# A change to a kernel

A Trainium2 kernel in raw Bass. Each change is traced through the code before it is run; then its result is given, and at the end why.

## The inputs

The reference program's inputs, by name, type and shape:

~~~text
r_bottom_output: float32 [2048, 128]
ids: int32 [2048, 26]
tbl_0: float32 [1250, 128]
tbl_1: float32 [1250, 128]
tbl_2: float32 [125000, 128]
tbl_3: float32 [12500, 128]
tbl_4: float32 [12500, 128]
tbl_5: float32 [12500, 128]
tbl_6: float32 [1000, 128]
tbl_7: float32 [12500, 128]
tbl_8: float32 [1250, 128]
tbl_9: float32 [12500, 128]
tbl_10: float32 [1000, 128]
tbl_11: float32 [12500, 128]
tbl_12: float32 [1000, 128]
tbl_13: float32 [12500, 128]
tbl_14: float32 [1000, 128]
tbl_15: float32 [1250, 128]
tbl_16: float32 [1000, 128]
tbl_17: float32 [1000, 128]
tbl_18: float32 [1000, 128]
tbl_19: float32 [1000, 128]
tbl_20: float32 [1250, 128]
tbl_21: float32 [1250, 128]
tbl_22: float32 [1000, 128]
tbl_23: float32 [12500, 128]
tbl_24: float32 [1250, 128]
tbl_25: float32 [1250, 128]
W_top1: float32 [479, 512]
b_top1: float32 [512]
W_top2: float32 [512, 256]
b_top2: float32 [256]
W_top3: float32 [256, 1]
~~~

## The kernel

This version passes the check below.

~~~python
from contextlib import ExitStack
import concourse.bass as bass
from concourse import mybir
LOOKED_UP = 8
def choose_tables(rows):
    small = sorted(sorted(range(len(rows)), key=lambda t: (rows[t], t))[:LOOKED_UP])
    return [t for t in range(len(rows)) if t not in small], small
def pack_groups(places):
    wanted = {7: 24, 5: 18}
    groups, start = [], 0
    for k in range(places // 3):
        height = min(wanted.get(k, 3 * k + 2), places - 1)
        groups.append((start, height, [j for j in range(3 * k, 3 * k + 3) if j > 0]))
        start += height
    return groups
def pair_order(places, features):
    def row(i, j):
        a, b = sorted((features[i], features[j]))
        return a * places - a * (a + 1) // 2 + b - a - 1
    order = []
    for _, _, cols in pack_groups(places):
        for i in range(cols[-1]):
            order += [row(i, j) for j in cols if j > i]
    return order
def dlrm_tower(nc, bottom, ids, id_rows, tables, small_tables, w1, w1_bottom, b1, w2, b2, w3, y_out):
    f32, f32r, i32 = mybir.dt.float32, mybir.dt.float32r, mybir.dt.int32
    ACT = mybir.ActivationFunctionType
    ALU = mybir.AluOpType
    BATCH, D = bottom.shape
    P = 128
    TILE = P
    HALVES = 2
    UNIT = TILE * HALVES
    UNITS = BATCH // UNIT
    SLOTS = 2 * HALVES
    H1, H2 = w1.shape[1], w2.shape[1]
    N1, N2 = H1 // P, H2 // P
    GATHERED, K = len(tables), len(small_tables)
    E = GATHERED + 1
    PLACES = E + K
    FB = 4
    TURNS = -(-E // FB)
    EVAC = HALVES * TURNS + K
    J = PLACES - 1
    ROWS = small_tables[0].shape[0]
    RCH = 8
    RP = ROWS // RCH
    assert RP * RCH == ROWS and RP <= P and all(t.shape[0] == ROWS for t in small_tables)
    HOT = 4
    PIECES = K * RCH // HOT
    RING = 4
    assert RCH == 2 * HOT and PIECES % RING == 0
    Q = 4
    QP = P // Q
    XB = 16
    BANKS = UNIT // Q // XB
    QX = UNIT // Q
    GROUPS = pack_groups(PLACES)
    PACK = 3
    CHUNKS = PACK + 1
    assert sum(h for _, h, _ in GROUPS) == P
    PACKS = Q * len(GROUPS)
    TURNED = 3
    assert EVAC % TURNED == 0
    ctx = ExitStack()
    with ctx:
        def sb(name, shape, dt):
            return ctx.enter_context(nc.sbuf_tensor(name, shape, dt))
        def pb(name, shape):
            return ctx.enter_context(nc.psum_tensor(name, shape, f32))
        def sem(name):
            return ctx.enter_context(nc.semaphore(name))
        emb = [sb(f"emb{s}", [P, E, D], f32) for s in range(SLOTS)]
        idx = [sb(f"idx{s}", [P, GATHERED], i32) for s in range(SLOTS)]
        xt = sb("xt", [P, UNIT, PLACES], f32)
        tab_hi = sb("tab_hi", [RP, K, RCH * D], f32r)
        tab_lo = sb("tab_lo", [RP, K, RCH * D], f32r)
        id_bc = sb("id_bc", [P, K, UNIT], i32)
        hot = sb("hot", [RP, RING, HOT, UNIT], f32r)
        row_i = sb("row_i", [P, RCH], i32)
        gram_sb = sb("gram_sb", [P, J, QX], f32)
        pairs = sb("pairs", [P, Q, PACK, QX], f32)
        pairs_hi = sb("pairs_hi", [P, PACK, UNIT], f32r)
        pairs_lo = sb("pairs_lo", [P, PACK, UNIT], f32r)
        bot_hi = sb("bot_hi", [P, UNIT], f32r)
        bot_lo = sb("bot_lo", [P, UNIT], f32r)
        w1_hi = sb("w1_hi", [P, CHUNKS, H1], f32r)
        w1_lo = sb("w1_lo", [P, CHUNKS, H1], f32r)
        w2_hi = sb("w2_hi", [P, N1, H2], f32r)
        w2_lo = sb("w2_lo", [P, N1, H2], f32r)
        w3_sb = sb("w3_sb", [P, N2], f32)
        b1_sb = sb("b1_sb", [P, N1], f32)
        b2_sb = sb("b2_sb", [P, N2], f32)
        h1_f = sb("h1_f", [P, 2, UNIT], f32)
        h1_hi = sb("h1_hi", [P, N1, UNIT], f32r)
        h1_lo = sb("h1_lo", [P, N1, UNIT], f32r)
        h2_sb = sb("h2_sb", [P, N2, UNIT], f32)
        y_sb = h2_sb[0:1, 0, :]
        ident = sb("ident", [P, P], f32)
        def stage(tensor, at, width):
            flat = tensor.rearrange("p a b -> p (a b)")
            return flat[:, at:at + width]
        w1_stage = stage(emb[3][:, :, :], 0, PACK * H1)
        bottom_stage = stage(emb[3][:, :, :], PACK * H1, H1)
        w2_stage = stage(emb[2][:, :, :], 0, N1 * H2)
        TAB = RCH * D
        IN_XT = 3
        spots = ([stage(xt[:, :, :], n * TAB, TAB) for n in range(IN_XT)]
                 + [stage(emb[1][:, :, :], 0, TAB), stage(emb[3][:, :, :], 0, TAB),
                    stage(emb[3][:, :, :], TAB, TAB), stage(gram_sb[:, :, :], 0, TAB),
                    stage(emb[2][:, :, :], N1 * H2, TAB)])
        assert K == len(spots) and N1 * H2 + TAB <= E * D and 2 * TAB <= E * D
        tab_stage = [spot[0:RP, :] for spot in spots]
        turned = pb("turned", [P, TURNED, FB * P])
        grams = pb("grams", [P, 2, 512])
        layer = pb("layer", [P, 2, 512])
        row_of = pb("row_of", [P, 512])
        gathered = [[sem(f"gathered{s}_{g}") for g in range(TURNS)] for s in range(SLOTS)]
        idx_in = [sem(f"idx_in{s}") for s in range(SLOTS)]
        bottom_in = [sem(f"bottom_in{s}") for s in range(SLOTS)]
        stage_zero = sem("stage_zero")
        tab_in = [sem(f"tab_in{t}") for t in range(K)]
        w1_in = sem("w1_in")
        w2_in = sem("w2_in")
        small_in = sem("small_in")
        tab_hi_done = sem("tab_hi_done")
        tab_split = sem("tab_split")
        w_hi_done = sem("w_hi_done")
        w_split = sem("w_split")
        pad_zero = sem("pad_zero")
        ident_zero = sem("ident_zero")
        ident_ready = sem("ident_ready")
        rows_made = sem("rows_made")
        rows_ready = sem("rows_ready")
        tile_begun = sem("tile_begun")
        ids_in = sem("ids_in")
        hot_ready = sem("hot_ready")
        hot_first_used = sem("hot_first_used")
        turned_ready = sem("turned_ready")
        looked_up = sem("looked_up")
        xt_ready = sem("xt_ready")
        bot_hi_ready = sem("bot_hi_ready")
        bot_lo_ready = sem("bot_lo_ready")
        gram_ready = sem("gram_ready")
        gram_out = [sem("gram_out_by_scalar"), sem("gram_out_by_vector")]
        packed = sem("packed")
        packed_by_pool = sem("packed_by_pool")
        pairs_hi_ready = sem("pairs_hi_ready")
        pairs_lo_ready = sem("pairs_lo_ready")
        layer1_done = sem("layer1_done")
        h1_hi_ready = sem("h1_hi_ready")
        h1_f_ready = sem("h1_f_ready")
        h1_lo_ready = sem("h1_lo_ready")
        layer2_done = sem("layer2_done")
        h2_ready = sem("h2_ready")
        layer3_done = sem("layer3_done")
        y_ready = sem("y_ready")
        y_stored = sem("y_stored")
        y_free = sem("y_free")
        block = ctx.enter_context(nc.Block())
        def places_of(g):
            return range(g * FB, min((g + 1) * FB, E))
        def first(u):
            return isinstance(u, int) and u == 0
        def last_unit(u):
            return isinstance(u, int) and u == UNITS - 1
        LOOKS = [("look", None, t) for t in range(K)]
        TURN0, TURN1 = ([("turn", h, g) for g in range(TURNS)] for h in range(HALVES))
        ITEMS = []
        for n in range(K):
            ITEMS.append(LOOKS[n])
            if n < TURNS:
                ITEMS.append(TURN0[n])
            else:
                ITEMS += TURN1[2 * (n - TURNS):2 * (n - TURNS) + 2]
        AHEAD = 5
        FIRST = LOOKS[0:3]
        for n in range(TURNS):
            FIRST += [TURN0[n], LOOKS[3 + n]]
        FIRST += TURN1
        EARLY = [item for item in ITEMS if item not in TURN1]
        def items_of(u):
            return FIRST if first(u) else EARLY if last_unit(u) else ITEMS
        def over_units(engine, step, apart=1):
            pairs_of_units = (UNITS - 1 - apart) // 2
            step(0, 0)
            with engine.Fori(0, pairs_of_units) as v:
                step(v * 2 + 1, 1)
                step(v * 2 + 2, 0)
            for u in range(1 + 2 * pairs_of_units, UNITS):
                step(u, u % 2)
        def fills_of(u):
            if not last_unit(u):
                return [(range(Q), n * XB) for n in range(BANKS)]
            return [(tiles, n * XB) for tiles in (range(0, Q // 2), range(Q // 2, Q)) for n in range(BANKS)]
        def copy_gram(engine, copy, u, n):
            tiles, at = fills_of(u)[n]
            rows = slice(tiles[0] * QP, (tiles[-1] + 1) * QP)
            engine.wait_ge(gram_ready, u * BANKS + n + 1)
            copy(gram_sb[rows, :, at:at + XB],
                 grams[rows, n % 2, 0:XB * J].rearrange("p (x j) -> p j x", j=J)).then_inc(gram_out[n % 2], 1)
        def send_packs(engine, numbers, done):
            for number in numbers:
                (start, height, cols), q = GROUPS[number // Q], number % Q
                engine.dma_start(
                    pairs[start:start + height, q, PACK - len(cols):PACK, :].rearrange("p c x -> p (c x)"),
                    gram_sb[q * QP:q * QP + height, cols[0] - 1:cols[-1], :].rearrange("p j x -> p (j x)"),
                ).then_inc(done, 16)
        def all_packed(engine, u):
            by_pool = len(POOL_PACKS) * 16 if last_unit(u) else 0
            engine.wait_ge(packed, (u + 1) * PACKS * 16 - by_pool)
            if by_pool:
                engine.wait_ge(packed_by_pool, by_pool)
        FIRST_PACKS, SECOND_PACKS = ([n for n in range(PACKS) if n % Q in tiles]
                                     for tiles in ((0, 1), (2, 3)))
        POOL_PACKS = SECOND_PACKS[1::5] + SECOND_PACKS[3::5]
        SP_PACKS = [n for n in SECOND_PACKS if n not in POOL_PACKS]
        @block.sync
        def _(sp):
            def load_tile(t, s):
                sp.dma_start(idx[s][:, :], ids[bass.ds(t * TILE, TILE), :]).then_inc(idx_in[s], 16)
                sp.dma_start(emb[s][:, 0, :], bottom[bass.ds(t * TILE, TILE), :]).then_inc(bottom_in[s], 16)
            sp.sem_inc(y_free, 1)
            load_tile(0, 0)
            sp.dma_start(id_bc[:, :, :], id_rows[:, 0:UNIT].partition_broadcast(P)).then_inc(ids_in, 16)
            for t in range(K):
                sp.dma_start(tab_stage[t], small_tables[t].rearrange("(p c) d -> p (c d)", c=RCH))\
                  .then_inc(tab_in[t], 16)
            sp.dma_start(w2_stage.rearrange("p (k n) -> p k n", k=N1),
                         w2.rearrange("(k p) n -> p k n", p=P)).then_inc(w2_in, 16)
            sp.dma_start(b1_sb[:, :], b1).then_inc(small_in, 16)
            sp.dma_start(b2_sb[:, :], b2).then_inc(small_in, 16)
            sp.dma_start(w3_sb[:, :], w3).then_inc(small_in, 16)
            sp.wait_ge(tab_split, IN_XT + 1)
            load_tile(1, 1)
            sp.wait_ge(stage_zero, 1)
            sp.dma_start(bottom_stage, w1_bottom).then_inc(w1_in, 16)
            at = 0
            for start, _, cols in GROUPS:
                c0 = PACK - len(cols)
                whole, width = cols[0], len(cols)
                sp.dma_start(w1_stage[start:start + whole, c0 * H1:PACK * H1],
                             w1[at:at + whole * width, :].rearrange("(i c) n -> i (c n)", c=width))\
                  .then_inc(w1_in, 16)
                at += whole * width
                for i in range(cols[0], cols[-1]):
                    n = cols[-1] - i
                    sp.dma_start(w1_stage[start + i:start + i + 1, (PACK - n) * H1:PACK * H1],
                                 w1[at:at + n, :].rearrange("(a c) n -> a (c n)", a=1)).then_inc(w1_in, 16)
                    at += n
            sp.wait_ge(tab_split, K)
            sp.wait_ge(w_split, 1)
            load_tile(2, 2)
            sp.wait_ge(w_split, 2)
            load_tile(3, 3)
            def step(u, par):
                more = not isinstance(u, int) or u + 2 < UNITS
                if more:
                    sp.wait_ge(turned_ready, u * HALVES * TURNS + TURNS)
                    load_tile((u + 2) * HALVES, par * HALVES)
                    sp.wait_ge(turned_ready, (u + 1) * HALVES * TURNS)
                    load_tile((u + 2) * HALVES + 1, par * HALVES + 1)
                if not first(u):
                    sp.wait_ge(pairs_lo_ready, u * PACK)
                for by in gram_out:
                    sp.wait_ge(by, (u + 1) * (BANKS // 2))
                if last_unit(u):
                    send_packs(sp, FIRST_PACKS, packed)
                    for by in gram_out:
                        sp.wait_ge(by, (u + 2) * (BANKS // 2))
                    send_packs(sp, SP_PACKS, packed)
                else:
                    send_packs(sp, range(PACKS), packed)
                if not first(u):
                    store(u - 1)
            def store(u):
                sp.wait_ge(y_ready, u + 1)
                sp.dma_start(y_out[bass.ds(u * UNIT, UNIT), :].rearrange("b c -> c b"), y_sb)\
                  .then_inc(y_stored, 16)
                sp.wait_ge(y_stored, (u + 1) * 16)
                sp.sem_inc(y_free, 1)
            over_units(sp, step, apart=3)
            store(UNITS - 1)
        @block.gpsimd
        def _(pool):
            pool.memset(ident[:, :], 0.0).then_inc(ident_zero, 1)
            pool.wait_ge(ident_zero, 1)
            pool.affine_select(out=ident[:, :], in_=ident[:, :], compare_op=ALU.not_equal, fill=1.0,
                               base=0, pattern=[[-1, P]], channel_multiplier=1).then_inc(ident_ready, 1)
            pool.iota(row_i[:, :], pattern=[[1, RCH]], base=0, channel_multiplier=RCH).then_inc(rows_made, 1)
            with pool.Fori(0, UNITS // 2) as v:
                for s in range(SLOTS):
                    pool.wait_ge(idx_in[s], (v + 1) * 16)
                    pool.sem_inc(tile_begun, 1)
                    for g in range(TURNS):
                        for e in places_of(g):
                            if e == 0:
                                continue
                            pool.indirect_dma_start(
                                emb[s][:, e, :], None, tables[e - 1],
                                bass.IndirectOffsetOnAxis(ap=idx[s][:, e - 1:e], axis=0),
                            ).then_inc(gathered[s][g], 16)
            pool.wait_ge(pairs_lo_ready, (UNITS - 1) * PACK)
            for by in gram_out:
                pool.wait_ge(by, (UNITS + 1) * (BANKS // 2))
            send_packs(pool, POOL_PACKS, packed_by_pool)
        @block.scalar
        def _(act):
            def table_high(t):
                act.wait_ge(tab_in[t], 16)
                nc.scalar.activation(tab_hi[:, t, :], tab_stage[t], ACT.Copy).then_inc(tab_hi_done, 1)
            def w2_high():
                act.wait_ge(w2_in, 16)
                nc.scalar.activation(w2_hi[:, :, :].rearrange("p k n -> p (k n)"), w2_stage,
                                     ACT.Copy).then_inc(w_hi_done, 1)
            def w1_high():
                act.wait_ge(w1_in, (1 + sum(len(cols) for _, _, cols in GROUPS)) * 16)
                nc.scalar.activation(w1_hi[:, 0:PACK, :].rearrange("p c n -> p (c n)"), w1_stage,
                                     ACT.Copy).then_inc(w_hi_done, 1)
                nc.scalar.activation(w1_hi[:, PACK, :], bottom_stage, ACT.Copy).then_inc(w_hi_done, 1)
                act.wait_ge(small_in, 3 * 16)
            def to_xt(u, n, item):
                kind, h, k = item
                src = turned[:, n % TURNED, :]
                if kind == "turn":
                    act.wait_ge(turned_ready, (u * HALVES + h) * TURNS + k + 1)
                    e = places_of(k)
                    dst = xt[:, h * TILE:(h + 1) * TILE, e[0]:e[-1] + 1]
                    src = src[:, 0:len(e) * P].rearrange("p (e b) -> p b e", b=P)
                else:
                    act.wait_ge(looked_up, u * K + k + 1)
                    dst, src = xt[:, :, E + k], src[:, 0:UNIT]
                nc.scalar.activation(dst, src, ACT.Copy).then_inc(xt_ready, 1)
            def next_ids(u):
                act.wait_ge(hot_ready, (u + 1) * PIECES)
                act.dma_start(id_bc[:, :, :], id_rows[:, bass.ds((u + 1) * UNIT, UNIT)].partition_broadcast(P))\
                   .then_inc(ids_in, 16)
            def gram_copies(u, fills):
                for n in fills:
                    copy_gram(act, lambda out, x: nc.scalar.activation(out, x, ACT.Copy), u, n)
            def pairs_high(u):
                all_packed(act, u)
                for c in range(PACK):
                    nc.scalar.activation(pairs_hi[:, c, :].rearrange("p (q x) -> p q x", q=Q), pairs[:, :, c, :],
                                         ACT.Copy).then_inc(pairs_hi_ready, 1)
            def bottom_high(u):
                if not first(u):
                    act.wait_ge(layer1_done, u * N1)
                nc.scalar.activation(bot_hi[:, :], xt[:, :, 0], ACT.Copy).then_inc(bot_hi_ready, 1)
            def h1_high(u, parts):
                for n in parts:
                    if n >= 2:
                        act.wait_ge(h1_lo_ready, u * N1 + n - 1)
                    act.wait_ge(layer1_done, u * N1 + n + 1)
                    out = layer[:, n % 2, 0:UNIT]
                    nc.scalar.activation(h1_f[:, n % 2, :], out, ACT.Relu, bias=b1_sb[:, n:n + 1])\
                      .then_inc(h1_f_ready, 1)
                    nc.scalar.activation(h1_hi[:, n, :], out, ACT.Relu, bias=b1_sb[:, n:n + 1])\
                      .then_inc(h1_hi_ready, 1)
            def h2_out(u):
                act.wait_ge(y_free, u + 1)
                for m in range(N2):
                    act.wait_ge(layer2_done, u * N2 + m + 1)
                    nc.scalar.activation(h2_sb[:, m, :], layer[:, m % 2, 0:UNIT], ACT.Relu,
                                         bias=b2_sb[:, m:m + 1]).then_inc(h2_ready, 1)
            def y_row(u):
                act.wait_ge(layer3_done, u + 1)
                nc.scalar.activation(y_sb, layer[0:1, 0, 0:UNIT], ACT.Copy).then_inc(y_ready, 1)
            def next_item(u, n):
                if n == 0:
                    act.wait_ge(gram_ready, (u + 1) * BANKS)
                if n == 1:
                    act.wait_ge(bot_lo_ready, u + 1)
                to_xt(u + 1, n, ITEMS[n])
            def step(u, par):
                for n, item in enumerate(items_of(u)):
                    if n < AHEAD:
                        continue
                    if item == LOOKS[-1] and not last_unit(u):
                        next_ids(u)
                    to_xt(u, n, item)
                if not first(u):
                    pairs_high(u - 1)
                gram_copies(u, (0, 2))
                if first(u):
                    w1_high()
                if last_unit(u):
                    for n, item in enumerate(TURN1):
                        to_xt(u, len(EARLY) + n, item)
                    gram_copies(u, (4, 6))
                    h1_high(u - 1, range(N1))
                    bottom_high(u)
                    h2_out(u - 1)
                    y_row(u - 1)
                    return
                if not first(u):
                    h1_high(u - 1, (0, 1))
                next_item(u, 0)
                if not first(u):
                    h1_high(u - 1, (2, 3))
                bottom_high(u)
                next_item(u, 1)
                next_item(u, 2)
                if not first(u):
                    h2_out(u - 1)
                next_item(u, 3)
                next_item(u, 4)
                if not first(u):
                    y_row(u - 1)
            for t in range(4):
                table_high(t)
            act.wait_ge(tab_split, IN_XT)
            to_xt(0, 0, FIRST[0])
            table_high(4)
            to_xt(0, 1, FIRST[1])
            table_high(5)
            to_xt(0, 2, FIRST[2])
            table_high(6)
            to_xt(0, 3, FIRST[3])
            table_high(7)
            to_xt(0, 4, FIRST[4])
            w2_high()
            over_units(act, step)
            pairs_high(UNITS - 1)
            h1_high(UNITS - 1, range(N1))
            h2_out(UNITS - 1)
            y_row(UNITS - 1)
        @block.vector
        def _(dve):
            nc.vector.memset(pairs[:, :, :, :].rearrange("p q c x -> p (q c x)"), 0.0).then_inc(pad_zero, 1)
            nc.vector.memset(grams[:, 0, :], 0.0).then_inc(pad_zero, 1)
            nc.vector.memset(grams[:, 1, :], 0.0).then_inc(pad_zero, 1)
            dve.wait_ge(rows_made, 1)
            nc.vector.tensor_copy(row_of[:, 0:RCH], row_i[:, :]).then_inc(rows_ready, 1)
            dve.wait_ge(rows_ready, 1)
            def one_hot(u, n):
                t, c = n * HOT // RCH, n * HOT % RCH
                before, unit = (n - RING, u) if n >= RING else (n - RING + PIECES, u - 1)
                if n == 0:
                    dve.wait_ge(ids_in, (u + 1) * 16)
                if not first(u) or before == n - RING:
                    used = looked_up if before % 2 else hot_first_used
                    dve.wait_ge(used, unit * K + before // 2 + 1)
                nc.vector.tensor_tensor(
                    hot[:, n % RING, :, :],
                    id_bc[0:RP, t, :].unsqueeze(1).broadcast_to([RP, HOT, UNIT]),
                    row_of[0:RP, c:c + HOT].unsqueeze(2).broadcast_to([RP, HOT, UNIT]),
                    ALU.is_equal).then_inc(hot_ready, 1)
            def table_low(t):
                dve.wait_ge(tab_hi_done, t + 1)
                nc.vector.tensor_tensor(tab_lo[:, t, :], tab_stage[t], tab_hi[:, t, :].bitcast(f32),
                                        ALU.subtract).then_inc(tab_split, 1)
            one_hot(0, 0)
            one_hot(0, 1)
            table_low(0)
            table_low(1)
            one_hot(0, 2)
            one_hot(0, 3)
            for t in range(2, K):
                if t in (2, 4):
                    table_low(t)
                    table_low(t + 1)
                elif t > 5:
                    table_low(t)
                if t == 7:
                    dve.wait_ge(w_hi_done, 1)
                    nc.vector.tensor_tensor(
                        w2_lo[:, :, :].rearrange("p k n -> p (k n)"), w2_stage,
                        w2_hi[:, :, :].rearrange("p k n -> p (k n)").bitcast(f32), ALU.subtract).then_inc(w_split, 1)
                if t == 4:
                    dve.wait_ge(tab_split, t + 2)
                    nc.vector.memset(w1_stage, 0.0).then_inc(stage_zero, 1)
                one_hot(0, 2 * t)
                one_hot(0, 2 * t + 1)
            def w1_low():
                dve.wait_ge(w_hi_done, 3)
                nc.vector.tensor_tensor(
                    w1_lo[:, 0:PACK, :].rearrange("p c n -> p (c n)"), w1_stage,
                    w1_hi[:, 0:PACK, :].rearrange("p c n -> p (c n)").bitcast(f32), ALU.subtract)
                nc.vector.tensor_tensor(w1_lo[:, PACK, :], bottom_stage, w1_hi[:, PACK, :].bitcast(f32),
                                        ALU.subtract).then_inc(w_split, 1)
                dve.wait_ge(small_in, 3 * 16)
            def gram_copies(u, fills):
                for n in fills:
                    copy_gram(dve, nc.vector.tensor_copy, u, n)
            def pairs_low(u):
                all_packed(dve, u)
                for c in range(PACK):
                    dve.wait_ge(pairs_hi_ready, u * PACK + c + 1)
                    nc.vector.tensor_tensor(
                        pairs_lo[:, c, :].rearrange("p (q x) -> p q x", q=Q), pairs[:, :, c, :],
                        pairs_hi[:, c, :].rearrange("p (q x) -> p q x", q=Q).bitcast(f32),
                        ALU.subtract).then_inc(pairs_lo_ready, 1)
            def bottom_low(u):
                dve.wait_ge(bot_hi_ready, u + 1)
                nc.vector.tensor_tensor(bot_lo[:, :], xt[:, :, 0], bot_hi[:, :].bitcast(f32),
                                        ALU.subtract).then_inc(bot_lo_ready, 1)
            def h1_low(u, parts):
                for n in parts:
                    dve.wait_ge(h1_f_ready, u * N1 + n + 1)
                    dve.wait_ge(h1_hi_ready, u * N1 + n + 1)
                    nc.vector.tensor_tensor(h1_lo[:, n, :], h1_f[:, n % 2, :], h1_hi[:, n, :].bitcast(f32),
                                            ALU.subtract).then_inc(h1_lo_ready, 1)
            def one_hots(u, pieces):
                for n in pieces:
                    one_hot(u, n)
            def step(u, par):
                if not first(u):
                    one_hots(u, range(6, PIECES))
                    pairs_low(u - 1)
                gram_copies(u, (1, 3))
                if first(u):
                    w1_low()
                if last_unit(u):
                    gram_copies(u, (5, 7))
                    h1_low(u - 1, range(N1))
                    bottom_low(u)
                    return
                one_hots(u + 1, (0, 1))
                if not first(u):
                    h1_low(u - 1, (0, 1))
                one_hots(u + 1, (2, 3))
                if not first(u):
                    h1_low(u - 1, (2, 3))
                bottom_low(u)
                one_hots(u + 1, (4, 5))
            over_units(dve, step)
            pairs_low(UNITS - 1)
            h1_low(UNITS - 1, range(N1))
        @block.tensor
        def _(pe):
            pe.wait_ge(ident_ready, 1)
            pe.wait_ge(pad_zero, 3)
            def turn(u, par, n, h, g):
                s = par * HALVES + h
                if g == 0:
                    pe.wait_ge(bottom_in[s], (u - par) * 8 + 16)
                e = places_of(g)
                pe.wait_ge(gathered[s][g], ((u - par) * 8 + 16) * len([x for x in e if x]))
                for k, place in enumerate(e):
                    last = nc.tensor.transpose(turned[:, n % TURNED, k * P:(k + 1) * P],
                                               emb[s][:, place, :], ident[:, :])
                last.then_inc(turned_ready, 1)
            def look_up(u, n, t):
                out = turned[:, n % TURNED, 0:UNIT]
                if first(u):
                    pe.wait_ge(tab_split, t + 1)
                for c in range(RCH):
                    piece = (t * RCH + c) // HOT
                    if c % HOT == 0:
                        pe.wait_ge(hot_ready, u * PIECES + piece + 1)
                    for tab in (tab_hi, tab_lo):
                        last = nc.tensor.matmul(
                            out, tab[:, t, c * D:(c + 1) * D],
                            hot[:, piece % RING, c % HOT, :],
                            start=(c == 0 and tab is tab_hi), stop=(c == RCH - 1 and tab is tab_lo))
                    if c % HOT == HOT - 1 and c < RCH - 1:
                        last.then_inc(hot_first_used, 1)
                last.then_inc(looked_up, 1)
            def three_passes(out, terms):
                n = 0
                for whi, wlo, xhi, xlo in terms:
                    for w, x in ((whi, xhi), (wlo, xhi), (whi, xlo)):
                        last = nc.tensor.matmul(out, w, x, start=(n == 0), stop=(n == 3 * len(terms) - 1))
                        n += 1
                return last
            def layer1(u, parts):
                for n in parts:
                    layer1_part(u, n)
            def layer1_part(u, n):
                if first(u) and n == 0:
                    pe.wait_ge(w_split, 2)
                if n == 0:
                    pe.wait_ge(bot_lo_ready, u + 1)
                    pe.wait_ge(pairs_lo_ready, (u + 1) * PACK)
                if n >= 2:
                    pe.wait_ge(h1_hi_ready, u * N1 + n - 1)
                cols = slice(n * P, (n + 1) * P)
                terms = [(w1_hi[:, c, cols], w1_lo[:, c, cols], pairs_hi[:, c, :], pairs_lo[:, c, :])
                         for c in range(PACK)]
                terms.append((w1_hi[:, PACK, cols], w1_lo[:, PACK, cols], bot_hi[:, :], bot_lo[:, :]))
                three_passes(layer[:, n % 2, 0:UNIT], terms).then_inc(layer1_done, 1)
            def layer2(u):
                pe.wait_ge(h1_lo_ready, (u + 1) * N1)
                for m in range(N2):
                    cols = slice(m * P, (m + 1) * P)
                    terms = [(w2_hi[:, k, cols], w2_lo[:, k, cols], h1_hi[:, k, :], h1_lo[:, k, :])
                             for k in range(N1)]
                    three_passes(layer[:, m % 2, 0:UNIT], terms).then_inc(layer2_done, 1)
            def layer3(u):
                pe.wait_ge(h2_ready, (u + 1) * N2)
                for m in range(N2):
                    last = nc.tensor.matmul(layer[0:1, 0, 0:UNIT], w3_sb[:, m:m + 1], h2_sb[:, m, :],
                                            start=(m == 0), stop=(m == N2 - 1))
                last.then_inc(layer3_done, 1)
            def gram(u, fills):
                for n in fills:
                    if not first(u) or n >= 2:
                        pe.wait_ge(gram_out[n % 2], u * (BANKS // 2) + n // 2)
                    tiles, at = fills_of(u)[n]
                    for x in range(XB):
                        for q in tiles:
                            b = q * QX + at + x
                            last = nc.tensor.matmul(
                                grams[QP * q:QP * q + J, n % 2, x * J:(x + 1) * J],
                                xt[:, b, 0:J], xt[:, b, 1:PLACES], start=True, stop=True)
                    last.then_inc(gram_ready, 1)
            def to_xt(u, par, n, item):
                kind, h, k = item
                if not first(u) or n >= TURNED:
                    pe.wait_ge(xt_ready, u * EVAC + n - TURNED + 1)
                if kind == "turn":
                    turn(u, par, n, h, k)
                else:
                    look_up(u, n, k)
            def step(u, par):
                for n, item in enumerate(items_of(u)):
                    if n >= AHEAD:
                        to_xt(u, par, n, item)
                if last_unit(u):
                    pe.wait_ge(xt_ready, u * EVAC + len(EARLY))
                    gram(u, range(BANKS))
                    for n, item in enumerate(TURN1):
                        to_xt(u, par, len(EARLY) + n, item)
                    pe.wait_ge(xt_ready, (u + 1) * EVAC)
                    gram(u, range(BANKS, 2 * BANKS))
                    layer1(u - 1, range(N1))
                    layer2(u - 1)
                    layer3(u - 1)
                    return
                pe.wait_ge(xt_ready, (u + 1) * EVAC)
                gram(u, range(BANKS))
                if first(u):
                    pe.wait_ge(small_in, 3 * 16)
                    for n in range(AHEAD):
                        to_xt(u + 1, 1 - par, n, ITEMS[n])
                    return
                layer1(u - 1, (0, 1))
                to_xt(u + 1, 1 - par, 0, ITEMS[0])
                layer1(u - 1, (2, 3))
                to_xt(u + 1, 1 - par, 1, ITEMS[1])
                to_xt(u + 1, 1 - par, 2, ITEMS[2])
                layer2(u - 1)
                to_xt(u + 1, 1 - par, 3, ITEMS[3])
                to_xt(u + 1, 1 - par, 4, ITEMS[4])
                layer3(u - 1)
            for n in range(AHEAD):
                to_xt(0, 0, n, FIRST[n])
            over_units(pe, step)
            layer1(UNITS - 1, range(N1))
            layer2(UNITS - 1)
            layer3(UNITS - 1)
TABLES = 26
def kernel(**inputs):
    import numpy as np
    import concourse.bacc as bacc
    from concourse.bass_utils import run_bass_kernel_spmd
    nc = bacc.Bacc("TRN2", target_bir_lowering=False, num_devices=1)
    arrays = {}
    def give(name, a):
        a = np.ascontiguousarray(a)
        arrays[name] = a
        return nc.dram_tensor(name, a.shape, mybir.dt.from_np(a.dtype), kind="ExternalInput").ap()
    def columns(a):
        return np.asarray(a).reshape(-1, 128).T
    large, small = choose_tables([inputs[f"tbl_{t}"].shape[0] for t in range(TABLES)])
    features = [0] + [t + 1 for t in large + small]
    places = len(features)
    order = pair_order(places, features)
    ids, w1 = np.asarray(inputs["ids"]), np.asarray(inputs["W_top1"])
    bottom = give("bottom", inputs["r_bottom_output"])
    y = nc.dram_tensor("y", (bottom.shape[0], 1), mybir.dt.float32, kind="ExternalOutput").ap()
    dlrm_tower(
        nc, bottom,
        give("ids_large", ids[:, large]),
        give("ids_small", ids[:, small].T),
        [give(f"tbl_{t}", inputs[f"tbl_{t}"]) for t in large],
        [give(f"tbl_{t}", inputs[f"tbl_{t}"]) for t in small],
        give("w1_pairs", w1[order]),
        give("w1_bottom", w1[len(order):]),
        give("b_top1", columns(inputs["b_top1"])),
        give("w_top2", inputs["W_top2"]),
        give("b_top2", columns(inputs["b_top2"])),
        give("w_top3", columns(inputs["W_top3"])),
        y)
    r = run_bass_kernel_spmd(nc, [arrays], core_ids=[0])
    return r.results[0]["y"]
~~~

## The check

Each version is built for the chip and then run in the instruction-level simulator with its race detector on. The run must end, and the outputs must be finite and agree with the reference within bounds. A version can fail by a data race, a semaphore race, a deadlock, NaN or inf, wrong values, a read of memory that it has not written, or a refusal by the build. The simulator fills memory that was never written with NaN and refuses most reads of bytes that still belong to an earlier tile.

## Change 1, to the kernel above

~~~diff
--- before.py
+++ after.py
@@ -53,7 +53,7 @@
     Q = 4
     QP = P // Q
     XB = 16
-    BANKS = UNIT // Q // XB
+    FILLS = UNIT // Q // XB * HALVES
     QX = UNIT // Q
     GROUPS = pack_groups(PLACES)
     PACK = 3
@@ -166,21 +166,13 @@
             return isinstance(u, int) and u == UNITS - 1
         LOOKS = [("look", None, t) for t in range(K)]
         TURN0, TURN1 = ([("turn", h, g) for g in range(TURNS)] for h in range(HALVES))
-        ITEMS = []
-        for n in range(K):
-            ITEMS.append(LOOKS[n])
-            if n < TURNS:
-                ITEMS.append(TURN0[n])
-            else:
-                ITEMS += TURN1[2 * (n - TURNS):2 * (n - TURNS) + 2]
-        AHEAD = 5
-        FIRST = LOOKS[0:3]
-        for n in range(TURNS):
-            FIRST += [TURN0[n], LOOKS[3 + n]]
-        FIRST += TURN1
-        EARLY = [item for item in ITEMS if item not in TURN1]
-        def items_of(u):
-            return FIRST if first(u) else EARLY if last_unit(u) else ITEMS
+        def early(u):
+            ahead = 3 if first(u) else 0
+            mixed = LOOKS[0:ahead]
+            for n in range(K - ahead):
+                mixed += LOOKS[ahead + n:ahead + n + 1] + TURN0[n:n + 1]
+            return mixed
+        EARLY = K + TURNS
         def over_units(engine, step, apart=1):
             pairs_of_units = (UNITS - 1 - apart) // 2
             step(0, 0)
@@ -189,14 +181,13 @@
                 step(v * 2 + 2, 0)
             for u in range(1 + 2 * pairs_of_units, UNITS):
                 step(u, u % 2)
-        def fills_of(u):
-            if not last_unit(u):
-                return [(range(Q), n * XB) for n in range(BANKS)]
-            return [(tiles, n * XB) for tiles in (range(0, Q // 2), range(Q // 2, Q)) for n in range(BANKS)]
+        def gram_fill(n):
+            half = FILLS // HALVES
+            return ([range(0, Q // 2), range(Q // 2, Q)][n // half], n % half * XB)
         def copy_gram(engine, copy, u, n):
-            tiles, at = fills_of(u)[n]
+            tiles, at = gram_fill(n)
             rows = slice(tiles[0] * QP, (tiles[-1] + 1) * QP)
-            engine.wait_ge(gram_ready, u * BANKS + n + 1)
+            engine.wait_ge(gram_ready, u * FILLS + n + 1)
             copy(gram_sb[rows, :, at:at + XB],
                  grams[rows, n % 2, 0:XB * J].rearrange("p (x j) -> p j x", j=J)).then_inc(gram_out[n % 2], 1)
         def send_packs(engine, numbers, done):
@@ -236,7 +227,11 @@
             sp.wait_ge(stage_zero, 1)
             sp.dma_start(bottom_stage, w1_bottom).then_inc(w1_in, 16)
             at = 0
-            for start, _, cols in GROUPS:
+            for k, (start, _, cols) in enumerate(GROUPS):
+                if k == len(GROUPS) - 2:
+                    sp.wait_ge(tab_split, K)
+                    sp.wait_ge(w_split, 1)
+                    load_tile(2, 2)
                 c0 = PACK - len(cols)
                 whole, width = cols[0], len(cols)
                 sp.dma_start(w1_stage[start:start + whole, c0 * H1:PACK * H1],
@@ -248,9 +243,6 @@
                     sp.dma_start(w1_stage[start + i:start + i + 1, (PACK - n) * H1:PACK * H1],
                                  w1[at:at + n, :].rearrange("(a c) n -> a (c n)", a=1)).then_inc(w1_in, 16)
                     at += n
-            sp.wait_ge(tab_split, K)
-            sp.wait_ge(w_split, 1)
-            load_tile(2, 2)
             sp.wait_ge(w_split, 2)
             load_tile(3, 3)
             def step(u, par):
@@ -258,21 +250,17 @@
                 if more:
                     sp.wait_ge(turned_ready, u * HALVES * TURNS + TURNS)
                     load_tile((u + 2) * HALVES, par * HALVES)
+                for by in gram_out:
+                    sp.wait_ge(by, u * (FILLS // 2) + FILLS // 4)
+                send_packs(sp, FIRST_PACKS, packed)
+                if not first(u):
+                    store(u - 1)
+                if more:
                     sp.wait_ge(turned_ready, (u + 1) * HALVES * TURNS)
                     load_tile((u + 2) * HALVES + 1, par * HALVES + 1)
-                if not first(u):
-                    sp.wait_ge(pairs_lo_ready, u * PACK)
                 for by in gram_out:
-                    sp.wait_ge(by, (u + 1) * (BANKS // 2))
-                if last_unit(u):
-                    send_packs(sp, FIRST_PACKS, packed)
-                    for by in gram_out:
-                        sp.wait_ge(by, (u + 2) * (BANKS // 2))
-                    send_packs(sp, SP_PACKS, packed)
-                else:
-                    send_packs(sp, range(PACKS), packed)
-                if not first(u):
-                    store(u - 1)
+                    sp.wait_ge(by, (u + 1) * (FILLS // 2))
+                send_packs(sp, SP_PACKS if last_unit(u) else SECOND_PACKS, packed)
             def store(u):
                 sp.wait_ge(y_ready, u + 1)
                 sp.dma_start(y_out[bass.ds(u * UNIT, UNIT), :].rearrange("b c -> c b"), y_sb)\
@@ -300,9 +288,8 @@
                                 emb[s][:, e, :], None, tables[e - 1],
                                 bass.IndirectOffsetOnAxis(ap=idx[s][:, e - 1:e], axis=0),
                             ).then_inc(gathered[s][g], 16)
-            pool.wait_ge(pairs_lo_ready, (UNITS - 1) * PACK)
             for by in gram_out:
-                pool.wait_ge(by, (UNITS + 1) * (BANKS // 2))
+                pool.wait_ge(by, UNITS * (FILLS // 2))
             send_packs(pool, POOL_PACKS, packed_by_pool)
         @block.scalar
         def _(act):
@@ -344,6 +331,7 @@
                     nc.scalar.activation(pairs_hi[:, c, :].rearrange("p (q x) -> p q x", q=Q), pairs[:, :, c, :],
                                          ACT.Copy).then_inc(pairs_hi_ready, 1)
             def bottom_high(u):
+                act.wait_ge(xt_ready, u * EVAC + EARLY + 1)
                 if not first(u):
                     act.wait_ge(layer1_done, u * N1)
                 nc.scalar.activation(bot_hi[:, :], xt[:, :, 0], ACT.Copy).then_inc(bot_hi_ready, 1)
@@ -366,59 +354,50 @@
             def y_row(u):
                 act.wait_ge(layer3_done, u + 1)
                 nc.scalar.activation(y_sb, layer[0:1, 0, 0:UNIT], ACT.Copy).then_inc(y_ready, 1)
-            def next_item(u, n):
-                if n == 0:
-                    act.wait_ge(gram_ready, (u + 1) * BANKS)
-                if n == 1:
-                    act.wait_ge(bot_lo_ready, u + 1)
-                to_xt(u + 1, n, ITEMS[n])
             def step(u, par):
-                for n, item in enumerate(items_of(u)):
-                    if n < AHEAD:
+                for n, item in enumerate(early(u)):
+                    if first(u) and n < 5:
                         continue
+                    if not first(u):
+                        if n == 0:
+                            act.wait_ge(gram_ready, u * FILLS)
+                        if n == 1:
+                            act.wait_ge(bot_lo_ready, u)
                     if item == LOOKS[-1] and not last_unit(u):
                         next_ids(u)
                     to_xt(u, n, item)
                 if not first(u):
                     pairs_high(u - 1)
-                gram_copies(u, (0, 2))
+                gram_copies(u, range(0, FILLS // 2, 2))
                 if first(u):
                     w1_high()
-                if last_unit(u):
-                    for n, item in enumerate(TURN1):
-                        to_xt(u, len(EARLY) + n, item)
-                    gram_copies(u, (4, 6))
-                    h1_high(u - 1, range(N1))
-                    bottom_high(u)
-                    h2_out(u - 1)
-                    y_row(u - 1)
-                    return
-                if not first(u):
+                else:
                     h1_high(u - 1, (0, 1))
-                next_item(u, 0)
+                to_xt(u, EARLY, TURN1[0])
                 if not first(u):
                     h1_high(u - 1, (2, 3))
                 bottom_high(u)
-                next_item(u, 1)
-                next_item(u, 2)
+                to_xt(u, EARLY + 1, TURN1[1])
                 if not first(u):
                     h2_out(u - 1)
-                next_item(u, 3)
-                next_item(u, 4)
+                to_xt(u, EARLY + 2, TURN1[2])
                 if not first(u):
                     y_row(u - 1)
+                to_xt(u, EARLY + 3, TURN1[3])
+                to_xt(u, EARLY + 4, TURN1[4])
+                gram_copies(u, range(FILLS // 2, FILLS, 2))
             for t in range(4):
                 table_high(t)
             act.wait_ge(tab_split, IN_XT)
-            to_xt(0, 0, FIRST[0])
+            to_xt(0, 0, early(0)[0])
             table_high(4)
-            to_xt(0, 1, FIRST[1])
+            to_xt(0, 1, early(0)[1])
             table_high(5)
-            to_xt(0, 2, FIRST[2])
+            to_xt(0, 2, early(0)[2])
             table_high(6)
-            to_xt(0, 3, FIRST[3])
+            to_xt(0, 3, early(0)[3])
             table_high(7)
-            to_xt(0, 4, FIRST[4])
+            to_xt(0, 4, early(0)[4])
             w2_high()
             over_units(act, step)
             pairs_high(UNITS - 1)
@@ -506,24 +485,17 @@
                     one_hot(u, n)
             def step(u, par):
                 if not first(u):
-                    one_hots(u, range(6, PIECES))
+                    one_hots(u, range(RING, PIECES))
                     pairs_low(u - 1)
-                gram_copies(u, (1, 3))
+                gram_copies(u, range(1, FILLS // 2, 2))
                 if first(u):
                     w1_low()
-                if last_unit(u):
-                    gram_copies(u, (5, 7))
+                else:
                     h1_low(u - 1, range(N1))
-                    bottom_low(u)
-                    return
-                one_hots(u + 1, (0, 1))
-                if not first(u):
-                    h1_low(u - 1, (0, 1))
-                one_hots(u + 1, (2, 3))
-                if not first(u):
-                    h1_low(u - 1, (2, 3))
                 bottom_low(u)
-                one_hots(u + 1, (4, 5))
+                if not last_unit(u):
+                    one_hots(u + 1, range(RING))
+                gram_copies(u, range(FILLS // 2 + 1, FILLS, 2))
             over_units(dve, step)
             pairs_low(UNITS - 1)
             h1_low(UNITS - 1, range(N1))
@@ -596,8 +568,8 @@
             def gram(u, fills):
                 for n in fills:
                     if not first(u) or n >= 2:
-                        pe.wait_ge(gram_out[n % 2], u * (BANKS // 2) + n // 2)
-                    tiles, at = fills_of(u)[n]
+                        pe.wait_ge(gram_out[n % 2], u * (FILLS // 2) + n // 2)
+                    tiles, at = gram_fill(n)
                     for x in range(XB):
                         for q in tiles:
                             b = q * QX + at + x
@@ -614,38 +586,27 @@
                 else:
                     look_up(u, n, k)
             def step(u, par):
-                for n, item in enumerate(items_of(u)):
-                    if n >= AHEAD:
-                        to_xt(u, par, n, item)
-                if last_unit(u):
-                    pe.wait_ge(xt_ready, u * EVAC + len(EARLY))
-                    gram(u, range(BANKS))
-                    for n, item in enumerate(TURN1):
-                        to_xt(u, par, len(EARLY) + n, item)
-                    pe.wait_ge(xt_ready, (u + 1) * EVAC)
-                    gram(u, range(BANKS, 2 * BANKS))
-                    layer1(u - 1, range(N1))
-                    layer2(u - 1)
-                    layer3(u - 1)
-                    return
-                pe.wait_ge(xt_ready, (u + 1) * EVAC)
-                gram(u, range(BANKS))
+                for n, item in enumerate(early(u)):
+                    to_xt(u, par, n, item)
+                pe.wait_ge(xt_ready, u * EVAC + EARLY)
+                gram(u, range(FILLS // 2))
                 if first(u):
                     pe.wait_ge(small_in, 3 * 16)
-                    for n in range(AHEAD):
-                        to_xt(u + 1, 1 - par, n, ITEMS[n])
-                    return
-                layer1(u - 1, (0, 1))
-                to_xt(u + 1, 1 - par, 0, ITEMS[0])
-                layer1(u - 1, (2, 3))
-                to_xt(u + 1, 1 - par, 1, ITEMS[1])
-                to_xt(u + 1, 1 - par, 2, ITEMS[2])
-                layer2(u - 1)
-                to_xt(u + 1, 1 - par, 3, ITEMS[3])
-                to_xt(u + 1, 1 - par, 4, ITEMS[4])
-                layer3(u - 1)
-            for n in range(AHEAD):
-                to_xt(0, 0, n, FIRST[n])
+                else:
+                    layer1(u - 1, (0, 1))
+                to_xt(u, par, EARLY, TURN1[0])
+                if not first(u):
+                    layer1(u - 1, (2, 3))
+                to_xt(u, par, EARLY + 1, TURN1[1])
+                if not first(u):
+                    layer2(u - 1)
+                to_xt(u, par, EARLY + 2, TURN1[2])
+                if not first(u):
+                    layer3(u - 1)
+                to_xt(u, par, EARLY + 3, TURN1[3])
+                to_xt(u, par, EARLY + 4, TURN1[4])
+                pe.wait_ge(xt_ready, (u + 1) * EVAC)
+                gram(u, range(FILLS // 2, FILLS))
             over_units(pe, step)
             layer1(UNITS - 1, range(N1))
             layer2(UNITS - 1)
~~~

### Trace

1. The diff, in order:
- `FILLS = UNIT // Q // XB * HALVES` replaces `BANKS`. With UNIT 256, Q 4, XB 16 it is 8.
- `early(u)` and `EARLY = K + TURNS` replace ITEMS, FIRST and AHEAD.
- `gram_fill` gives every unit half fills: quadrants 0-1, then 2-3, in the two `grams` banks. `copy_gram` counts by FILLS.
- SP: `load_tile(2, 2)` moves inside the w1 loads. `step` sends FIRST_PACKS, stores, loads the second tile, then sends SECOND_PACKS. The `pairs_lo_ready` wait goes.
- Pool: the `pairs_lo_ready` wait goes and the gram_out count changes.
- ACT: `bottom_high` gains an `xt_ready` wait, and TURN1 items and gram copies are reordered.
- DVE: one-hot pieces 0-3 are made ahead, and h1_low, bottom_low and copies are reordered.
- PE: first-half gram, then the MLP mixed with TURN1, then second-half gram.

2. Constants. 26 tables and K = 8 give GATHERED 18, E 19, PLACES 27, J 26, TURNS 5, EVAC 18, EARLY 13, PACKS 36. `early(0)` is L0 L1 L2, then L3 T0, L4 T1, L5 T2, L6 T3, L7 T4: 13 items. `early(u)` is L0 T0 ... L4 T4 L5 L6 L7: 13 items. TURN1 takes indices 13 to 17, so the `turned` ring continues, since 18 % 3 = 0. None of the names ITEMS, FIRST and AHEAD remains in use.

3. Start-up, with item 3 now L3 and item 4 now T0. Can the table splits deadlock? DVE's pieces 4 and 5 wait for L0, 6 and 7 for L1. `table_low(4)` waits for `table_high(4)`, which follows ACT's copy of L0; `table_low(5)` follows L1's. Pieces 8, 9 wait for L2. Pieces 10, 11 wait for L3, which needs tab_split 4, pieces 6, 7 and `xt_ready` 1. Pieces 12, 13 wait for L4 (item 5), which needs `xt_ready` 3, tab_split 5 and pieces 8, 9. `table_low(7)` needs `table_high(7)`, behind L3's copy. `w2_high` follows T0's copy, whose gathers need only slot 0. Pieces 14, 15 wait for L5, which needs `xt_ready` 5 and pieces 10, 11. Every wait points backwards.

4. `load_tile(2, 2)` inside the w1 loop at k = 7 waits for tab_split 8 and w_split 1. Does either need the remaining w1 loads? Both come from DVE's prologue (t = 7), which never waits on `w1_in`. `w1_high` comes after ACT's first gram copies. Table 7 and w2 in emb[2] have been read by then, so slot 2 is free and no cycle forms.

5. First-half gram. `b = q * QX + at + x` with q in 0, 1 covers 0 to 127. Those xt rows are filled by TURN0, and the looked-up places by LOOKS, all within `xt_ready` u*18+13, the count PE waits for. Meanwhile ACT's TURN1 writes rows 128 to 255, which are disjoint. The second half waits for (u+1)*18. So reads follow writes.

6. xt overwritten by the next unit: L0 of u writes all 256 rows of place 19. `act.wait_ge(gram_ready, u * FILLS)` at n = 0 covers all eight fills of u-1. Place 0 is rewritten from n = 1 after `bot_lo_ready` u. Could TURN1[1] race with DVE's `bottom_low` reading `xt[:, :, 0]`? It writes places 4 to 7, interleaved but never the same bytes; ACT and DVE likewise write interleaved x ranges of `gram_sb` rows in the passing code. TURN1[0] writes place 0 before `bottom_high`, and the `xt_ready` u*18+14 wait covers that read.

7. `grams` banks. Fill n waits for `gram_out[n % 2]` at u*4 + n//2. For u = 0, n = 2 waits for 1, n = 7 for 3; at u = 1, n = 0 waits for 4. Each is precisely the copy of the preceding fill in that bank, so PE and a reader never share it. Rows 26 to 31 of each quadrant were zeroed by the pad memsets. Copies of fills 0, 2, 4, 6 are on ACT, and 1, 3, 5, 7 on DVE.

8. The dropped `pairs_lo_ready` wait: can FIRST_PACKS(u) overwrite `pairs` while `pairs_low(u-1)` reads it? SP waits for `gram_out` at u*4+2 from both engines. DVE's fills 1 and 3 come after `pairs_low(u-1)` on its queue, and ACT's 0 and 2 after `pairs_high(u-1)`. The Trainium skill (PSUM page) calls both queues strict FIFO. `w1_low` shows the same reliance: only its second subtract increments `w_split`, yet load_tile(3,3) replaces part of what the first reads. Pool's final send waits for UNITS*4, later still. This closes through the copies.

9. `gram_sb` reuse and the pack count. ACT and DVE both pass `all_packed(u-1)`, u*576, before copying u's first fills, so both sets of u-1 packs have landed. FIRST_PACKS(u) cannot feed that count early, being behind those copies. In the last unit, FIRST plus SP_PACKS go to `packed` and POOL_PACKS to their own semaphore; the totals agree.

10. A middle step, u = 5, for a cycle. PE: early, gram 0-3, layer1 0-1, T1[0], layer1 2-3, T1[1], layer2, T1[2], layer3, T1[3], T1[4], gram 4-7. ACT has the matching order: copies 0 and 2, h1 0-1, T1[0], h1 2-3, bottom_high, T1[1], h2, T1[2], y, T1[3], T1[4], copies 4 and 6. DVE: pieces 4-15, pairs_low, copies 1 and 3, h1_low 0-3, bottom_low, pieces 0-3 of u+1, copies 5 and 7. ACT's `next_ids` at L7 needs piece 15, which needs L5, already evacuated. The four early pieces need L6 and L7 of u and ids issued at L7. No wait looks ahead.

11. SP at u: `store(u-1)` waits for y_row, which precedes T1[3] and does not need SECOND_PACKS(u). `h2_out(u-1)` needs `y_free` u, from store(u-2) in the previous step. Slots are refilled only after turned_ready u*10+5 and u*10+10, after all their transposes.

12. Operand reuse in the MLP. `pairs_high(u-1)` overwrites operands of layer1(u-2); ACT's `bottom_high(u-1)` already waited for `layer1_done` (u-1)*N1. `bot_lo` follows `bot_hi_ready` behind the same kind of wait. `layer` bank 0 of unit u's layer1 is behind pairs_lo, hence pairs_hi, hence y_row(u-1).

13. Weighing: no fault met. The riskiest new access is the early FIRST_PACKS write into `pairs`, closed by `sp.wait_ge(by, u * (FILLS // 2) + FILLS // 4)` with the copies queued behind the pair splits. The forecast is a pass.

Verdict before the run: it passes the check (chance of passing: 88 in 100).

### Result

The version passed the check.

## Why change 1 passed

A near version failed with a data race:

~~~text
RaceCondition: Single-core race (core 0)
READ(xt) without proper synchronization with prior op WRITE(xt) which is Activation instruction #28, but this READ is only synchronized with Activation instructions through #24.
Prior Instruction I-798 : ACT Activation wait:S[turned_ready]>=6 out=[dt.float32@xt_set+3456:[[6912, 128], [27, 128], [1, 4]]] in=[dt.float32@turned_set+512:[[1536, 128], [1, 128], [128, 4]], 0, 1, 0] func=ActivationFunctionType.Copy  update:S[xt_ready]++1
Current Instruction I-799 : ACT Activation out=[dt.float32r@bot_hi_set:[[256, 128], [1, 256]]] in=[dt.float32@xt_set:[[6912, 128], [27, 256]], 0, 1, 0] func=ActivationFunctionType.Copy  update:S[bot_hi_ready]++1
~~~

From that version to this one:

~~~diff
--- before.py
+++ after.py
@@ -332,4 +332,5 @@
                                          ACT.Copy).then_inc(pairs_hi_ready, 1)
             def bottom_high(u):
+                act.wait_ge(xt_ready, u * EVAC + EARLY + 1)
                 if not first(u):
                     act.wait_ge(layer1_done, u * N1)
~~~

The change could most easily have broken at `bottom_high`. `to_xt(u, EARLY, TURN1[0])` writes places 0 to 3 of `xt` rows 128 to 255, and with only `h1_high` between (nothing in unit 0) the same engine reads `xt[:, :, 0]`. The new `act.wait_ge(xt_ready, u * EVAC + EARLY + 1)` holds that read until item 13 has completed: 14 in unit 0. Only ACT increments `xt_ready`.

The near version lacks just this line. Its message names the pair: I-798 writes at `xt_set+3456`, which is 128 × 27, row 128 place 0, after `turned_ready` 6; I-799 reads place 0 of all 256 rows into `bot_hi`. The read was synchronized only through Activation #24, while the write is #28.

The earlier kernel needed no such line. `next_item(u, 0)`, or in the last unit the copies of fills 4 and 6, waited first on `gram_ready`, and PE's gram had waited for `xt_ready` at `(u + 1) * EVAC`.

The deciding rule comes from the message: issue order on one engine does not make a read after a write safe. The Trainium skill (VectorE page) supports it, with a ScalarE accumulator case measured stale. This pair on a chip: not run.

The trace in hindsight. The forecast was right. Step 6 decided it: it placed TURN1[0]'s write of place 0 just before `bottom_high` and closed the read with the `xt_ready` wait at u*18+14, the very line the near version lacks. Step 13 ranked the early FIRST_PACKS write as riskiest; the near run shows the `xt` read was another place where one line decided. The pass settles, for the checker, step 8's doubt about dropping the `pairs_lo_ready` wait and the deadlock questions of steps 3, 4 and 10. It settles nothing about a chip.

To carry over. When a reordering puts a read close behind a write of the same bytes on the same engine, check that a wait on the completion count of the writer or of a later compute instruction of that engine, an explicit drain, or a chain through another engine as in the earlier kernel, stands between them.
